# A change to a kernel

A Trainium2 kernel in raw Bass. Each change is traced through the code before it is run; then its result is given, and at the end why.

## The inputs

From the reference program:

~~~python
kernel_name = 'mk_macaron_d2_jaxref_r8_04b47e'
~~~

The reference program's inputs, by name, type and shape:

~~~text
L0_attn_x: float32 [8, 1024, 128]
L0_attn_W_in: float32 [128, 512]
L0_attn_conv_w: float32 [256, 1, 4]
L0_attn_W_x: float32 [256, 32]
L0_attn_W_dt: float32 [16, 256]
L0_attn_b_dt: float32 [256]
L0_attn_W_Bp: float32 [16, 256]
L0_attn_D_param: float32 [256]
L0_attn_W_out: float32 [256, 128]
L0_ffn_ln_w: float32 [128]
L0_ffn_Wg: float32 [128, 8]
L0_ffn_bg: float32 [8]
L0_ffn_W1a: float32 [8, 128, 512]
L0_ffn_b1a: float32 [8, 512]
L0_ffn_W1b: float32 [8, 128, 512]
L0_ffn_b1b: float32 [8, 512]
L0_ffn_W2: float32 [8, 512, 128]
L0_ffn_b2: float32 [8, 128]
L1_attn_in_proj_w: float32 [512, 128]
L1_attn_conv_w: float32 [256, 1, 4]
L1_attn_conv_b: float32 [256]
L1_attn_x_proj_w: float32 [192, 64]
L1_attn_dt_proj_w: float32 [256, 16]
L1_attn_dt_proj_b: float32 [256]
L1_attn_A_log: float32 [256, 16]
L1_attn_Dskip: float32 [256]
L1_attn_out_proj_w: float32 [128, 256]
L1_ffn_router_w: float32 [8, 128]
L1_ffn_w1: float32 [8, 128, 512]
L1_ffn_w2: float32 [8, 512, 128]
~~~

## The kernel

This version passes the check below. Parts that the changes do not touch are left out, as marked.

~~~python
import numpy as np
import concourse.bass as bass
from concourse import mybir
from contextlib import ExitStack, contextmanager
F32 = mybir.dt.float32
BF16 = mybir.dt.bfloat16
I32 = mybir.dt.int32
ALU = mybir.AluOpType
ACT = mybir.ActivationFunctionType
AX = mybir.AxisListType
P = 128
D = 128
SEQS = 8
SEQ = 1024
TOK = SEQS * SEQ
# ... lines 16 to 28 left out
HALVES = INNER // P
CONV = 4
def wait(eng, sem, value):
    if isinstance(value, int) and value <= 0:
        return
    eng.wait_ge(sem, value)
# ... lines 35 to 50 left out
def chain(eng, sem):
    count = [0]
    def link(ins):
        count[0] += 1
        ins.then_inc(sem, 1)
        eng.wait_ge(sem, count[0])
# ... lines 57 to 59 left out
    before = nc.snapshot_sems()
# ... lines 61 to 108 left out
def row_statistics(nc, c, tag, mean, rstd, rms, loads):
    with ExitStack() as ctx:
# ... lines 111 to 122 left out
        def _(dve):
# ... lines 124 to 129 left out
            link(nc.vector.tensor_tensor(dif[:, :], stats[:, :, 1], stats[:, :, 4], ALU.subtract))
# ... lines 131 to 143 left out
def moe(nc, c, tag, gated, w, gather):
# ... lines 145 to 148 left out
    with ExitStack() as ctx:
        def sb(name, shape, dt=F32):
            return ctx.enter_context(nc.sbuf_tensor(f"{tag}_{name}", shape, dt))
        def sem(name):
            return nc.alloc_semaphore(f"{tag}_{name}")
# ... lines 154 to 160 left out
        w_loaded = sem("w_loaded")
        gate_loaded = sem("gate_loaded")
# ... lines 163 to 179 left out
        with ExitStack() as rc:
# ... lines 181 to 241 left out
            def _(dve):
                link = chain(dve, dve_step)
                dve.wait_ge(gate_loaded, 48 if gated else 16)
                def centre(g, slot):
# ... lines 246 to 250 left out
                    for k in range(GRP):
                        t = g * GRP + k
                        if gated:
                            nc.vector.scalar_tensor_tensor(
                                out=xc[:, slot % 2, k:k + 1, :], in0=c.x[:, at(t), :], scalar=mean[:, at(t)],
                                in1=ln_w[:, :].unsqueeze(1), op0=ALU.subtract, op1=ALU.mult).then_inc(centred, 1)
                        else:
                            nc.vector.tensor_scalar(xs[:, slot, k:k + 1, :], c.x[:, at(t), :], mean[:, at(t)],
                                                    rstd[:, at(t)], ALU.subtract, ALU.mult).then_inc(xs_ready, 1)
# ... lines 260 to 272 left out
                else:
                    link(nc.vector.tensor_copy(L[:, :, :], lps3))
                    link(nc.vector.tensor_reduce(m[0][:, :], L[:, :, :], AX.X, ALU.max))
                    nc.vector.tensor_tensor(t8[:, :, :], L[:, :, :],
                                            m[0][:, :].unsqueeze(2).to_broadcast([P, NT, E]),
                                            ALU.subtract).then_inc(logits_shifted, 1)
# ... lines 279 to 296 left out
                if gated:
                    nc.vector.tensor_tensor(ind[:, :], m[1][:, :], m[0][:, :], ALU.subtract).then_inc(logits_shifted, 1)
# ... lines 299 to 314 left out
                link(nc.vector.tensor_tensor(u8[:, :, :], t8[:, :, :], tot3, ALU.subtract))
# ... lines 316 to 326 left out
                link(nc.vector.tensor_tensor(run_base[:, :], run_end[:, :], cnt[:, :], ALU.subtract))
                for k in range(2):
# ... lines 329 to 342 left out
                    link(nc.vector.tensor_scalar(ind[:, :], ind[:, :], c.drop_row[:, 0:1], None, ALU.subtract))
# ... lines 344 to 346 left out
                for k in range(2):
# ... lines 348 to 351 left out
                    link(nc.vector.tensor_tensor(low[k][:, :], low[k][:, :], high[k][:, :], ALU.subtract))
# ... lines 353 to 726 left out
class Combined:
    TILES = SEQ // P
    LINKS = 7
    def __init__(self, nc, c, tag, sb, got):
# ... lines 731 to 738 left out
        def sem(name):
            return nc.alloc_semaphore(f"{tag}_{name}")
        self.index_staged, self.begun, self.gathered = sem("index_staged"), sem("get_begun"), sem("gathered")
        self.added, self.stat_step, self.link_step = sem("added"), sem("stat_step"), sem("stat_link")
        self.var_ready, self.root_ready, self.summed = sem("var_ready"), sem("root_ready"), sem("summed")
# ... lines 744 to 758 left out
    def add(self, dve, s):
# ... lines 760 to 773 left out
        self.link(dve, s, 0, nc.vector.tensor_tensor(dif, stats[:, :, 1], stats[:, :, 4], ALU.subtract))
# ... lines 775 to 787 left out
def gated_scan(nc, c, tag, w):
    NS = 16
    HC = SEQ // 512
    PAIR = 2 * NS
    with ExitStack() as ctx:
        def sb(name, shape, dt=F32):
            return ctx.enter_context(nc.sbuf_tensor(f"{tag}_{name}", shape, dt))
        def sem(name):
            return nc.alloc_semaphore(f"{tag}_{name}")
# ... lines 797 to 817 left out
        loaded, cleared = sem("loaded"), sem("cleared")
        xn_ready, xpad_ready, conv_step, conv_ready = sem("xn_ready"), sem("xpad_ready"), sem("conv_step"), sem("conv_ready")
        u_ready, exp_ready, log_ready, soft_step = sem("u_ready"), sem("exp_ready"), sem("log_ready"), sem("soft_step")
        scanned, y_ready, y_gated = sem("scanned"), sem("y_ready"), sem("y_gated")
# ... lines 822 to 824 left out
        full = {r: [sem(f"{r}{i}_full") for i in range(n)] for r, (n, _) in ROLES.items()}
        free = {r: [sem(f"{r}{i}_free") for i in range(n)] for r, (n, _) in ROLES.items()}
# ... lines 827 to 837 left out
        def turns(eng, turn):
            turn(0, 0, True, False)
            turn(1, 1, False, False)
            with eng.Fori(1, (SEQS - 2) // 2) as i:
                turn(i * 2, 0, False, False)
                turn(i * 2 + 1, 1, False, False)
            turn(SEQS - 2, 0, False, False)
            turn(SEQS - 1, 1, False, True)
        def has(s):
            return not isinstance(s, int) or s < SEQS
# ... lines 848 to 863 left out
        def _(pool):
# ... lines 865 to 882 left out
            gate(SEQS - 1, 1)
        @block.tensor
        def _(pe):
# ... lines 886 to 902 left out
            def middle(s, slot):
                pe.wait_ge(u_ready, s * HALVES + HALVES)
# ... lines 905 to 942 left out
            project_out(SEQS - 1)
        @block.scalar
        def _(act):
# ... lines 946 to 955 left out
            def projected(s, slot):
                wait(act, conv_ready, s * HALVES)
                wait(act, u_ready, s * HALVES)
# ... lines 959 to 972 left out
                for m in range(HALVES):
                    act.wait_ge(conv_ready, s * HALVES + m + 1)
                    nc.scalar.activation(u[slot][:, m, :], conv[:, m, :], ACT.Silu).then_inc(u_ready, 1)
# ... lines 976 to 1002 left out
        def _(dve):
            dve.wait_ge(loaded, LOADS)
            def normalise(s):
# ... lines 1006 to 1008 left out
                for j in range(SEQ // P):
                    t = s * (SEQ // P) + j
                    nc.vector.tensor_scalar(xn[:, j:j + 1, :], c.x[:, at(t), :], mean[:, at(t)], rstd[:, at(t)],
                                            ALU.subtract, ALU.mult).then_inc(xn_ready, 1)
# ... lines 1013 to 1061 left out
            def add_out(s):
                for g in range(2):
                    use = Use("out", s, g)
                    use.read(dve)
                    t = s * 2 + g
                    nc.vector.tensor_tensor(c.x[:, at(t, GRP), :], c.x[:, at(t, GRP), :],
                                            use.ps[:, :].rearrange("p (j d) -> p j d", j=GRP), ALU.add).then_inc(use.free, 1)
            def turn(s, slot, first, last):
                if not last:
                    normalise(s + 1)
                if not first:
                    scan(s - 1, 1 - slot)
                middle(s, slot)
                if not last:
                    convolve(s + 1)
                if not first:
                    add_out(s - 1)
                if has(s + 2):
                    combined.add(dve, s + 2)
            combined.add(dve, 0)
            normalise(0)
            combined.add(dve, 1)
            convolve(0)
            turns(dve, turn)
            scan(SEQS - 1, 1)
            add_out(SEQS - 1)
def selective_scan(nc, c, tag, w):
    NS = 16
    HC = SEQ // 512
    TILES = SEQ // P
    ALLN = HALVES * NS
    PAIR = 2 * NS
    RING = 3
    STEPS = SEQS * ALLN
    with ExitStack() as ctx:
        def sb(name, shape, dt=F32):
            return ctx.enter_context(nc.sbuf_tensor(f"{tag}_{name}", shape, dt))
        def sem(name):
            return nc.alloc_semaphore(f"{tag}_{name}")
        def ps(name, width):
            return ctx.enter_context(nc.psum_tensor(f"{tag}_{name}", [P, width], F32))
        bc_rows = nc.dram_tensor(f"{tag}_bc_rows", [2, HALVES, 2, 2, NS, SEQ], F32, kind="Internal").ap()
        w_z = sb("w_z", [D, INNER])
        w_conv = sb("w_conv", [D, CONV, INNER])
        w_out = sb("w_out", [P, HALVES, D])
        w_xd = sb("w_xd", [P, HALVES, 3, 2, NS])
        w_dt = sb("w_dt", [PAIR, HALVES, P])
        d_skip = sb("d_skip", [P, HALVES])
        dt_b = sb("dt_b", [P, HALVES])
        conv_b = sb("conv_b", [P, HALVES])
        minus_one = sb("minus_one", [P, 1])
        decay = sb("decay", [P, HALVES, NS])
        got = sb("got", [P, 2, TILES, D])
        index = sb("index", [P, 2, TILES], I32)
        stats = sb("stats", [P, TILES, 6])
        moments = sb("moments", [P, TILES, 2])
        rstd = sb("rstd", [P, TILES])
        spread = sb("spread", [P, TILES])
        minus_half = sb("minus_half", [P, TILES])
        shift = sb("shift", [P, TILES])
        xn = sb("xn", [P, TILES, D])
        xnT = sb("xnT", [D, CONV - 1 + SEQ])
        u = [sb(f"u{i}", [P, HALVES, SEQ]) for i in range(2)]
        z = sb("z", [P, HALVES, SEQ])
        y = sb("y", [P, HALVES, SEQ])
        xd = sb("xd", [3 * PAIR, HALVES, SEQ])
        delta = [sb(f"delta{i}", [P, HALVES, SEQ]) for i in range(2)]
        du = [sb(f"du{i}", [P, HALVES, SEQ]) for i in range(2)]
        e = sb("e", [P, HALVES, SEQ])
        e1 = sb("e1", [P, HALVES, SEQ])
        taps = e[:, :, :].rearrange("p h t -> p (h t)")[:, 0:CONV * INNER].rearrange("p (k i) -> p k i", k=CONV)
        w_u = e1[:, 0, 0:INNER]
        B_row = [sb(f"B_row{i}", [P, SEQ]) for i in range(RING)]
        C_row = [sb(f"C_row{i}", [P, SEQ]) for i in range(RING)]
        dBu = [sb(f"dBu{i}", [P, SEQ]) for i in range(RING)]
        prod = [sb(f"prod{i}", [P, SEQ]) for i in range(2)]
        dA = [ps(f"dA{i}", SEQ) for i in range(2)]
        y_ps = ps("y_ps", SEQ)
        banks = [ps(f"bank{i}", 512) for i in range(2)]
        loaded, cleared, conv_taps, decay_ready = sem("loaded"), sem("cleared"), sem("conv_taps"), sem("decay_ready")
# ... lines 1142 to 1148 stand in the diff
        prod_used, y_ready, y_gated = sem("prod_used"), sem("y_ready"), sem("y_gated")
        full = [sem(f"bank{i}_full") for i in range(2)]
        free = [sem(f"bank{i}_free") for i in range(2)]
        order = []
        for s in range(-1, SEQS + 1):
            t = s + 1
            if s >= 1:
                order += [("out", s - 1, g) for g in range(2)]
            if 0 <= s < SEQS:
                order += [("z", s, k) for k in range(HALVES * HC)]
            if t < SEQS:
                order += [("turned", t, g) for g in range(2)]
                for role in ("conv", "xd", "dt"):
                    order += [(role, t, k) for k in range(HALVES * HC)]
        place = {key: i for i, key in enumerate(order)}
        class Use:
            def __init__(self, role, s, k):
                i = place[role, s, k]
                self.before = i // 2
                self.ps, self.full, self.free = banks[i % 2], full[i % 2], free[i % 2]
            def fill(self, pe):
                wait(pe, self.free, self.before)
            def read(self, eng):
                eng.wait_ge(self.full, self.before + 1)
            def taken(self, eng):
                eng.wait_ge(self.free, self.before + 1)
        def windows(step, slot, step_last=False):
            for s in range(-1, SEQS + 1):
                for i in range(ALLN):
                    if 0 <= s < SEQS and not step_last:
                        step(s * ALLN + i)
                    slot(s, s + 1 if s + 1 < SEQS else None, i)
                    if 0 <= s < SEQS and step_last:
                        step(s * ALLN + i)
        def half_of(q):
            return q // NS % HALVES, q % NS
        LOADS = 16 * (4 + 4 + 2 * 2 * HALVES)
        block = ctx.enter_context(nc.Block())
        @block.sync
        def _(sp):
            def load(dst, src, **kw):
                sp.dma_start(dst, src, **kw).then_inc(loaded, 16)
            load(w_u, w["w_in"][:, 0:INNER])
            load(w_z[:, :], w["w_in"][:, INNER:2 * INNER])
            load(w_out[:, :, :], w["w_out"].rearrange("(h p) d -> p h d", p=P))
            load(taps, w["taps"].rearrange("(a k) i -> a k i", a=1).to_broadcast([P, CONV, INNER]))
            load(d_skip[:, :], w["d_skip"].rearrange("(h p) -> p h", p=P), allow_slow_non_contiguous=True)
            load(dt_b[:, :], w["dt_b"].rearrange("(h p) -> p h", p=P), allow_slow_non_contiguous=True)
            load(conv_b[:, :], w["conv_b"].rearrange("(h p) -> p h", p=P), allow_slow_non_contiguous=True)
            load(decay[:, :, :], w["a_log"].rearrange("(h p) n -> p h n", p=P))
            sp.wait_ge(cleared, 5)
            for h in range(HALVES):
                for j in range(2):
                    head, rows = 2 * h + j, at(j, P // 2)
                    load(w_xd[rows, h, :, j, :], w["w_x"][:, head, :].rearrange("d (k n) -> d k n", k=3))
                    load(w_dt[at(j, NS), h, rows], w["w_dt"][:, head, :])
            def load_B(q):
                if q >= STEPS:
                    return
                h, n = half_of(q)
                wait(sp, dBu_ready, q - RING + 1)
                for j in range(2):
                    sp.dma_start(B_row[q % RING][at(j, P // 2), :],
                                 bc_rows[q // ALLN % 2, h, 0, j, n:n + 1, :].to_broadcast([P // 2, SEQ])
                                 ).then_inc(B_loaded[q % RING], 16)
            def load_C(q):
                if q >= STEPS:
                    return
                h, n = half_of(q)
                wait(sp, prod_ready, q - RING + 1)
                for j in range(2):
                    sp.dma_start(C_row[q % RING][at(j, P // 2), :],
                                 bc_rows[q // ALLN % 2, h, 1, j, n:n + 1, :].to_broadcast([P // 2, SEQ])
                                 ).then_inc(C_loaded[q % RING], 16)
            def step(q):
                load_B(q + RING + 2)
                load_C(q + RING)
            def slot(s, t, i):
                if t is not None and i == 22:
                    for k in (2, 3):
                        Use("xd", t, k).taken(sp)
                    wait(sp, prod_ready, (t - 1) * ALLN)
                    for h in range(HALVES):
                        sp.dma_start(bc_rows[t % 2, h, :, :, :, :].rearrange("k j n t -> (k j n) t"),
                                     xd[PAIR:3 * PAIR, h, :]).then_inc(bc_stored, 16)
                if t is not None and i == 25:
                    sp.wait_ge(bc_stored, t * 32 + 32)
                    if t == 0:
                        for q in range(RING):
                            load_B(q)
                            load_C(q)
                if s == -1 and i == ALLN - 1:
                    for q in range(RING, RING + 2):
                        load_B(q)
            sp.wait_ge(loaded, LOADS)
            windows(step, slot)
        @block.gpsimd
        def _(pool):
            nc.gpsimd.memset(xnT[:, 0:CONV - 1], 0.0).then_inc(cleared, 1)
            nc.gpsimd.memset(w_xd[:, :, :, :, :], 0.0).then_inc(cleared, 1)
            nc.gpsimd.memset(w_dt[:, :, :], 0.0).then_inc(cleared, 1)
            nc.gpsimd.memset(minus_one[:, :], -1.0).then_inc(cleared, 1)
            nc.gpsimd.memset(minus_half[:, :], -0.5).then_inc(cleared, 1)
            def stage_index(t):
                wait(pool, gathered, t * 16 * 2 * TILES)
                for k in range(2):
                    nc.gpsimd.tensor_copy(index[:, k, :], c.get_i[k][:, at(t, TILES)]).then_inc(index_staged, 1)
                pool.wait_ge(index_staged, t * 2 + 2)
            def gather(t, i):
                k, j = i // TILES, i % TILES
                wait(pool, added, (t - 1) * 2 * TILES + i + 1)
                pool.indirect_dma_start(got[:, k, j, :], None, c.rows_out,
                                        bass.IndirectOffsetOnAxis(index[:, k, j:j + 1], 0)).then_inc(gathered, 16)
            def take_root(t):
                pool.wait_ge(spread_ready, t * 2 + 2)
# ... lines 1264 to 1286 stand in the diff
                nc.gpsimd.tensor_tensor(y[:, h, :], y[:, h, :], z[:, h, :], ALU.mult).then_inc(y_gated, 1)
            def input_of(q):
                if q >= STEPS:
# ... lines 1290 to 1296 stand in the diff
            def step(q):
                input_of(q + 2)
            def slot(s, t, i):
                if s >= 1 and i == 1:
                    gate(s - 1, 1)
                if 0 <= s < SEQS and i == 17:
                    gate(s, 0)
                if t is not None and t + 1 < SEQS:
                    if i == 4:
                        stage_index(t + 1)
                    if 5 <= i < 5 + 2 * TILES:
# ... lines 1308 to 1317 stand in the diff
            pool.wait_ge(cleared, 5)
            stage_index(0)
            for i in range(2 * TILES):
                gather(0, i)
            windows(step, slot)
        @block.tensor
        def _(pe):
            def reduce(q):
                h, n = half_of(q)
                if n == 0:
                    wait(pe, y_ready, q // NS)
                pe.wait_ge(prod_ready, q + 1)
                for cc in range(HC):
                    ins = nc.tensor.matmul(y_ps[:, at(cc, 512)], c.ident[:, :], prod[q % 2][:, at(cc, 512)],
                                           start=(n == 0), stop=(n == NS - 1))
                ins.then_inc(prod_used, 1)
            def project_out(s, g, part):
                use = Use("out", s, g)
                if part == 0:
                    pe.wait_ge(y_gated, s * HALVES + HALVES)
                    use.fill(pe)
                for j in range(2 * part, 2 * part + 2):
                    for h in range(HALVES):
                        ins = nc.tensor.matmul(use.ps[:, at(j, P)], y[:, h, at(g * GRP + j, P)], w_out[:, h, :],
                                               start=(h == 0), stop=(h == HALVES - 1))
                if part == 1:
                    ins.then_inc(use.full, 1)
            def project_z(s, k):
                use = Use("z", s, k)
                use.fill(pe)
                nc.tensor.matmul(use.ps[:, :], w_z[:, at(k // HC, P)], xnT[:, CONV - 1 + k % HC * 512:CONV - 1 + (k % HC + 1) * 512],
                                 start=True, stop=True).then_inc(use.full, 1)
            def turn_rows(t, g):
                use = Use("turned", t, g)
                pe.wait_ge(xn_ready, t * TILES + (g + 1) * GRP)
                use.fill(pe)
                for k in range(GRP):
                    ins = nc.tensor.transpose(use.ps[:, at(k, P)], xn[:, g * GRP + k, :], c.ident[:, :])
                ins.then_inc(use.full, 1)
            def convolve(t, k, part):
                use = Use("conv", t, k)
                m, cc = k // HC, k % HC
                if part == 0:
                    for g in range(2):
                        Use("turned", t, g).taken(pe)
                    use.fill(pe)
                for tap in range(2 * part, 2 * part + 2):
                    ins = nc.tensor.matmul(use.ps[:, :], w_conv[:, tap, at(m, P)], xnT[:, cc * 512 + tap:cc * 512 + tap + 512],
                                           start=(tap == 0), stop=(tap == CONV - 1))
                if part == 1:
                    ins.then_inc(use.full, 1)
            def project_x(t, k):
                use = Use("xd", t, k)
                h, cc = k // HC, k % HC
                pe.wait_ge(u_ready, t + 1)
                use.fill(pe)
                nc.tensor.matmul(use.ps[0:3 * PAIR, :], w_xd[:, h, :, :, :].rearrange("p k j n -> p (k j n)"),
                                 u[t % 2][:, h, at(cc, 512)], start=True, stop=True).then_inc(use.full, 1)
            def project_dt(t, k):
                use = Use("dt", t, k)
                h, cc = k // HC, k % HC
                Use("xd", t, k).taken(pe)
                use.fill(pe)
                nc.tensor.matmul(use.ps[:, :], w_dt[:, h, :], xd[0:PAIR, h, at(cc, 512)],
                                 start=True, stop=True).then_inc(use.full, 1)
            def slot(s, t, i):
                if s >= 1 and 3 <= i < 7:
                    project_out(s - 1, (i - 3) // 2, (i - 3) % 2)
                if 0 <= s < SEQS and 7 <= i < 9:
                    for k in range(2 * (i - 7), 2 * (i - 7) + 2):
                        project_z(s, k)
                if t is not None:
                    if i == 9:
                        for g in range(2):
                            turn_rows(t, g)
                    if 10 <= i < 18:
                        convolve(t, (i - 10) // 2, (i - 10) % 2)
                    if 19 <= i < 21:
                        for k in range(2 * (i - 19), 2 * (i - 19) + 2):
                            project_x(t, k)
                    if 21 <= i < 23:
                        for k in range(2 * (i - 21), 2 * (i - 21) + 2):
                            project_dt(t, k)
            pe.wait_ge(loaded, LOADS)
            pe.wait_ge(cleared, 5)
            pe.wait_ge(conv_taps, CONV)
            windows(reduce, slot, step_last=True)
        @block.scalar
        def _(act):
            def decay_of(q):
# ... lines 1408 to 1414 stand in the diff
            def normalise(t):
                act.wait_ge(norm_step, t * 2 + 2)
                if t > 0:
                    Use("turned", t - 1, 1).read(act)
                for j in range(TILES):
                    nc.scalar.activation(xn[:, j:j + 1, :], c.x[:, at(t * TILES + j), :], ACT.Identity,
                                         scale=rstd[:, j:j + 1], bias=shift[:, j:j + 1]).then_inc(xn_ready, 1)
            def rows_turned(t, g):
                use = Use("turned", t, g)
                use.read(act)
                nc.scalar.copy(xnT[:, CONV - 1 + g * 512:CONV - 1 + (g + 1) * 512], use.ps[:, :]).then_inc(use.free, 1)
            def convolved(t, k):
                use = Use("conv", t, k)
                use.read(act)
                wait(act, y_ready, (t - 1) * HALVES)
                nc.scalar.activation(u[t % 2][:, k // HC, at(k % HC, 512)], use.ps[:, :], ACT.Identity,
                                     bias=conv_b[:, k // HC:k // HC + 1]).then_inc(use.free, 1)
            def gate_copy(s, k):
                use = Use("z", s, k)
                use.read(act)
                wait(act, y_gated, s * HALVES)
                nc.scalar.copy(z[:, k // HC, at(k % HC, 512)], use.ps[:, :]).then_inc(use.free, 1)
            def silu_z(s):
                for k in (2, 3):
                    Use("z", s, k).taken(act)
                nc.scalar.activation(z[:, :, :], z[:, :, :], ACT.Silu).then_inc(z_ready, 1)
            def silu_u(t):
                for k in (2, 3):
                    Use("conv", t, k).taken(act)
                nc.scalar.activation(u[t % 2][:, :, :], u[t % 2][:, :, :], ACT.Silu).then_inc(u_ready, 1)
            def x_projected(t, k):
                use = Use("xd", t, k)
                use.read(act)
                if t > 0:
                    last = Use("dt", t - 1, HALVES * HC - 1)
                    last.read(act)
                    act.wait_ge(bc_stored, t * 32)
                nc.scalar.copy(xd[:, k // HC, at(k % HC, 512)], use.ps[0:3 * PAIR, :]).then_inc(use.free, 1)
            def dt_projected(t, k):
# ... lines 1454 to 1460 stand in the diff
                                     bias=dt_b[:, h:h + 1]).then_inc(use.free, 1)
            def exponent(t, h):
                act.wait_ge(abs_done, t * 4 + h * 2 + 2)
                nc.scalar.activation(e[:, h, :], e[:, h, :], ACT.Exp, scale=-1.0).then_inc(soft_act, 1)
                act.wait_ge(soft_act, t * 6 + h * 2 + 1)
                nc.scalar.activation(e1[:, h, :], e[:, h, :], ACT.Identity, bias=1.0).then_inc(soft_act, 1)
            def logarithm(t):
                act.wait_ge(soft_act, t * 6 + 4)
                wait(act, dBu_ready, (t - 1) * ALLN)
                nc.scalar.activation(du[t % 2][:, :, :], e1[:, :, :], ACT.Ln).then_inc(soft_act, 1)
                act.wait_ge(soft_act, t * 6 + 5)
                for k in (2, 3):
                    Use("dt", t, k).taken(act)
                nc.scalar.activation(e1[:, :, :], e1[:, :, :], ACT.Identity, bias=minus_one[:, :]).then_inc(soft_act, 1)
            def step(q):
                decay_of(q + 1)
            def slot(s, t, i):
                if t is not None:
                    if i == 8:
                        normalise(t)
                if 0 <= s < SEQS:
                    if 7 <= i < 9:
                        for k in range(2 * (i - 7), 2 * (i - 7) + 2):
                            gate_copy(s, k)
                    if i == 14:
                        silu_z(s)
                if t is not None:
                    if i == 9:
                        for g in range(2):
                            rows_turned(t, g)
                    if 10 <= i < 18 and i % 2 == 1:
                        convolved(t, (i - 10) // 2)
                    if i == 18:
                        silu_u(t)
                    if 19 <= i < 21:
                        for k in range(2 * (i - 19), 2 * (i - 19) + 2):
                            x_projected(t, k)
                    if 21 <= i < 23:
                        for k in range(2 * (i - 21), 2 * (i - 21) + 2):
                            dt_projected(t, k)
                    if 23 <= i < 25:
                        exponent(t, i - 23)
                    if i == 25:
                        logarithm(t)
                if s == -1 and i == ALLN - 1:
                    decay_of(0)
            act.wait_ge(loaded, LOADS)
            act.wait_ge(cleared, 5)
            nc.scalar.activation(decay[:, :, :], decay[:, :, :], ACT.Exp).then_inc(decay_ready, 1)
            act.wait_ge(decay_ready, 1)
            nc.scalar.mul(decay[:, :, :], decay[:, :, :], -1.0).then_inc(decay_ready, 1)
            act.wait_ge(decay_ready, 2)
            windows(step, slot)
        @block.vector
        def _(dve):
            def combine(t, i):
                k = i // TILES
                j = i % TILES
                dve.wait_ge(gathered, (t * 2 * TILES + 2 * TILES) * 16)
                if k == 1:
                    dve.wait_ge(added, t * 2 * TILES + j + 1)
                row = t * TILES + j
                nc.vector.scalar_tensor_tensor(
                    out=c.x[:, at(row), :], in0=got[:, k, j, :].unsqueeze(1), scalar=c.weight[k][:, at(row)],
                    in1=c.x[:, at(row), :], op0=ALU.mult, op1=ALU.add).then_inc(added, 1)
            def statistics(t):
                dve.wait_ge(added, (t + 1) * 2 * TILES)
                for j in range(TILES):
                    nc.vector.bn_stats(stats[:, j:j + 1, :], c.x[:, at(t * TILES + j), :]).then_inc(stat_done, 1)
            def scales(t):
                dve.wait_ge(stat_done, (t + 1) * TILES)
                wait(dve, xn_ready, t * TILES)
                for j in range(TILES):
                    nc.vector.bn_aggr(moments[:, j, :], stats[:, j, :]).then_inc(moments_done, 1)
# ... lines 1535 to 1540 stand in the diff
                rows = at(s * 2 + g, GRP)
                nc.vector.tensor_tensor(c.x[:, rows, :], c.x[:, rows, :],
                                        use.ps[:, :].rearrange("p (j d) -> p j d", j=GRP), ALU.add).then_inc(use.free, 1)
            def finish(s, h):
                dve.wait_ge(prod_used, s * ALLN + h * NS + NS)
                if s > 0:
                    for g in range(2):
                        Use("out", s - 1, g).read(dve)
                nc.vector.scalar_tensor_tensor(out=y[:, h, :], in0=u[s % 2][:, h, :], scalar=d_skip[:, h:h + 1],
                                               in1=y_ps[:, :], op0=ALU.mult, op1=ALU.add).then_inc(y_ready, 1)
            def step(q):
                h, n = half_of(q)
                dve.wait_ge(dA_ready, q + 1)
                dve.wait_ge(dBu_ready, q + 1)
                nc.vector.tensor_tensor_scan(dA[q % 2][:, :], dA[q % 2][:, :], dBu[q % RING][:, :], 0.0,
                                             ALU.mult, ALU.add).then_inc(scanned, 1)
                if n == 0 and q > 0:
                    finish((q - 1) // ALLN, half_of(q - 1)[0])
                dve.wait_ge(scanned, q + 1)
                dve.wait_ge(C_loaded[q % RING], (q // RING + 1) * 32)
                wait(dve, prod_used, q - 1)
                nc.vector.tensor_tensor(prod[q % 2][:, :], dA[q % 2][:, :], C_row[q % RING][:, :],
                                        ALU.mult).then_inc(prod_ready, 1)
            def slot(s, t, i):
                if s == SEQS and i == 0:
                    finish(SEQS - 1, HALVES - 1)
                if t is not None:
                    if i < 4:
                        for k in range(4 * i, 4 * i + 4):
                            combine(t, k)
                    if i == 4:
# ... lines 1572 to 1577 stand in the diff
            for tap in range(CONV):
                nc.vector.tensor_tensor(w_conv[:, tap, :], w_u, taps[:, tap, :], ALU.mult).then_inc(conv_taps, 1)
            windows(step, slot)
def store_result(nc, c, out):
    with ExitStack() as ctx:
        stored = nc.alloc_semaphore("stored")
        block = ctx.enter_context(nc.Block())
        o_v = out.rearrange("b s d -> (b s) d").rearrange("(j p) d -> p j d", p=P)
        @block.sync
        def _(sp):
            for q in range(4):
                sp.dma_start(o_v[:, at(q, NT // 4), :], c.x[:, at(q, NT // 4), :]).then_inc(stored, 16)
            sp.wait_ge(stored, 64)
def program(nc, a, out, stages=range(6)):
    with ExitStack() as ctx:
        def sb(name, shape, dt=F32):
            return ctx.enter_context(nc.sbuf_tensor(name, shape, dt))
        c = Core()
        c.x = sb("x_res", [P, NT, D])
        c.ident = sb("ident", [P, P])
        c.before = sb("before", [P, P], BF16)
        c.ones_bf = sb("ones_bf", [P, P], BF16)
        c.ones_f = sb("ones_f", [P, NT])
        c.weight = [sb(f"weight{k}", [P, NT]) for k in range(2)]
        c.get_i = [sb(f"get{k}", [P, NT], I32) for k in range(2)]
        c.expert_id = sb("expert_id", [P, NT, E])
        c.drop_row = sb("drop_row", [P, 1])
        c.block_row = sb("block_row", [P, NBLK + 2])
        c.low = sb("low", [P, P])
        c.high = sb("high", [P, ROWS // P])
        c.token = sb("token", [P, NT])
        c.rows_in = nc.dram_tensor("rows_in", [TOK, D], F32, kind="Internal").ap()
        c.rows_out = nc.dram_tensor("rows_out", [ROWS, D], F32, kind="Internal").ap()
        load_and_constants(nc, c, a["L0_attn_x"])
        def moe0(tag, gather):
            w = {"gate": a["L0_ffn_Wg"], "gate_b": a["L0_ffn_bg"], "ln_w": a["L0_ffn_ln_w"],
                 "up": [(a["L0_ffn_W1a"].rearrange("e d f -> d e f"), 0, F),
                        (a["L0_ffn_W1b"].rearrange("e d f -> d e f"), F, F)],
                 "down": [a["L0_ffn_W2"][:, at(k, P), :].rearrange("e f d -> f e d") for k in range(FC)],
                 "b1a": a["L0_ffn_b1a"], "b1b": a["L0_ffn_b1b"], "b2": a["L0_ffn_b2"],
                 "n_loads": 2 + FC + 2 * FC + 1}
            moe(nc, c, tag, True, w, gather)
        def moe1(tag, gather):
            w = {"gate": a["L1_ffn_router_w"].rearrange("e d -> d e"),
                 "up": [(a["L1_ffn_w1"].rearrange("e d f -> d e f"), 0, F)],
                 "down": [a["L1_ffn_w2"][:, at(k, P), :].rearrange("e f d -> f e d") for k in range(FC)],
                 "n_loads": 1 + FC}
            moe(nc, c, tag, False, w, gather)
        def scan0(tag):
            gated_scan(nc, c, tag, {
                "w_in": a["L0_attn_W_in"], "w_out": a["L0_attn_W_out"], "conv_w": a["L0_attn_conv_w"],
                "d_skip": a["L0_attn_D_param"], "dt_b": a["L0_attn_b_dt"], "w_x": a["L0_attn_W_x"],
                "w_dt": a["L0_attn_W_dt"], "w_b": a["L0_attn_W_Bp"]})
        def scan1(tag):
            selective_scan(nc, c, tag, {
                "w_in": a["in_proj_T"], "w_out": a["out_proj_T"], "taps": a["conv_taps"],
                "conv_b": a["L1_attn_conv_b"], "d_skip": a["L1_attn_Dskip"], "dt_b": a["L1_attn_dt_proj_b"],
                "a_log": a["L1_attn_A_log"], "w_x": a["x_proj_T"], "w_dt": a["dt_proj_T"]})
        steps = [lambda: moe0("m0", False), lambda: scan0("s0"), lambda: moe0("m1", True),
                 lambda: moe1("m2", False), lambda: scan1("s1"), lambda: moe1("m3", True)]
        for s in stages:
            with layer_semaphores(nc):
                steps[s]()
        store_result(nc, c, out)
def laid_out(inputs):
    a = {k: np.ascontiguousarray(v) for k, v in inputs.items()}
    a["in_proj_T"] = np.ascontiguousarray(a["L1_attn_in_proj_w"].T)
    a["out_proj_T"] = np.ascontiguousarray(a["L1_attn_out_proj_w"].T)
    a["conv_taps"] = np.ascontiguousarray(a["L1_attn_conv_w"][:, 0, :].T)
    a["x_proj_T"] = np.ascontiguousarray(a["L1_attn_x_proj_w"].reshape(4, 48, 64).transpose(2, 0, 1))
    a["dt_proj_T"] = np.ascontiguousarray(a["L1_attn_dt_proj_w"].reshape(4, 64, 16).transpose(2, 0, 1))
    for name in ("L1_attn_in_proj_w", "L1_attn_out_proj_w", "L1_attn_x_proj_w", "L1_attn_dt_proj_w",
                 "L1_attn_conv_w"):
        del a[name]
    return a
def kernel(**inputs):
    import concourse.bacc as bacc
    from concourse.bass_utils import run_bass_kernel_spmd
    nc = bacc.Bacc("TRN2", target_bir_lowering=False, num_devices=1)
    arrays = laid_out(inputs)
    aps = {k: nc.dram_tensor(f"in_{k}", v.shape, mybir.dt.from_np(v.dtype), kind="ExternalInput").ap()
           for k, v in arrays.items()}
    out = nc.dram_tensor("out_x", (SEQS, SEQ, D), F32, kind="ExternalOutput").ap()
# ... lines 1661 to 1663 left out
~~~

## The check

Each version is built for the chip and then run in the instruction-level simulator with its race detector on. The run must end, and the outputs must be finite and agree with the reference within bounds. A version can fail by a data race, a semaphore race, a deadlock, NaN or inf, wrong values, a read of memory that it has not written, or a refusal by the build. The simulator fills memory that was never written with NaN and refuses most reads of bytes that still belong to an earlier tile.

## Change 1, to the kernel above

~~~diff
--- before.py
+++ after.py
@@ -1142,7 +1142,7 @@
         index_staged, gathered, added, stat_done = sem("index_staged"), sem("gathered"), sem("added"), sem("stat_done")
         moments_done, norm_step, xn_ready, abs_done = sem("moments_done"), sem("norm_step"), sem("xn_ready"), sem("abs_done")
         spread_ready, u_ready, z_ready = sem("spread_ready"), sem("u_ready"), sem("z_ready")
-        bc_stored, soft_act, soft_pool = sem("bc_stored"), sem("soft_act"), sem("soft_pool")
+        bc_stored, soft_act, soft_sum, du_ready = sem("bc_stored"), sem("soft_act"), sem("soft_sum"), sem("du_ready")
         B_loaded = [sem(f"B_loaded{i}") for i in range(RING)]
         C_loaded = [sem(f"C_loaded{i}") for i in range(RING)]
         dA_ready, dBu_ready, scanned, prod_ready = sem("dA_ready"), sem("dBu_ready"), sem("scanned"), sem("prod_ready")
@@ -1264,23 +1264,11 @@
                 nc.gpsimd.tensor_tensor(rstd[:, :], spread[:, :], minus_half[:, :], ALU.pow).then_inc(norm_step, 1)
                 pool.wait_ge(norm_step, t * 2 + 1)
                 nc.gpsimd.tensor_tensor(shift[:, :], shift[:, :], rstd[:, :], ALU.mult).then_inc(norm_step, 1)
-            def soften(t, h, i):
-                done = t * 4 * HALVES + 4 * h
-                if i == 0:
-                    pool.wait_ge(soft_act, t * 6 + 6)
-                    nc.gpsimd.tensor_tensor(e[:, h, :], e[:, h, :], e1[:, h, :], ALU.subtract).then_inc(soft_pool, 1)
-                elif i == 1:
-                    pool.wait_ge(soft_pool, done + 1)
-                    nc.gpsimd.tensor_tensor(e[:, h, :], e[:, h, :], du[t % 2][:, h, :], ALU.add).then_inc(soft_pool, 1)
-                elif i == 2:
-                    pool.wait_ge(soft_pool, done + 2)
-                    nc.gpsimd.tensor_tensor(delta[t % 2][:, h, :], delta[t % 2][:, h, :], e[:, h, :],
-                                            ALU.add).then_inc(soft_pool, 1)
-                else:
-                    pool.wait_ge(soft_pool, done + 3)
-                    pool.wait_ge(u_ready, t + 1)
-                    nc.gpsimd.tensor_tensor(du[t % 2][:, h, :], delta[t % 2][:, h, :], u[t % 2][:, h, :],
-                                            ALU.mult).then_inc(soft_pool, 1)
+            def inputs(t, h):
+                pool.wait_ge(soft_sum, t * 3 * HALVES + 3 * h + 3)
+                pool.wait_ge(u_ready, t + 1)
+                nc.gpsimd.tensor_tensor(du[t % 2][:, h, :], delta[t % 2][:, h, :], u[t % 2][:, h, :],
+                                        ALU.mult).then_inc(du_ready, 1)
             def gate(s, h):
                 pool.wait_ge(y_ready, s * HALVES + h + 1)
                 pool.wait_ge(z_ready, s + 1)
@@ -1290,7 +1278,7 @@
                     return
                 s, (h, n) = q // ALLN, half_of(q)
                 pool.wait_ge(B_loaded[q % RING], (q // RING + 1) * 32)
-                pool.wait_ge(soft_pool, s * 4 * HALVES + 4 * h + 4)
+                pool.wait_ge(du_ready, s * HALVES + h + 1)
                 wait(pool, scanned, q - RING + 1)
                 nc.gpsimd.tensor_tensor(dBu[q % RING][:, :], du[s % 2][:, h, :], B_row[q % RING][:, :],
                                         ALU.mult).then_inc(dBu_ready, 1)
@@ -1308,10 +1296,10 @@
                         gather(t + 1, i - 5)
                 if t is not None and i == 7:
                     take_root(t)
-                if 0 <= s < SEQS and i in (0, 2):
-                    soften(s, 1, 2 + i // 2)
-                if t is not None and i >= ALLN - 6:
-                    soften(t, (i - (ALLN - 6)) // 4, (i - (ALLN - 6)) % 4)
+                if 0 <= s < SEQS and i == 1:
+                    inputs(s, 1)
+                if t is not None and i == ALLN - 2:
+                    inputs(t, 0)
                 if s == -1 and i == ALLN - 1:
                     input_of(0)
                     input_of(1)
@@ -1408,7 +1396,7 @@
                 if q >= STEPS:
                     return
                 s, (h, n) = q // ALLN, half_of(q)
-                act.wait_ge(soft_pool, s * 4 * HALVES + 4 * h + 3)
+                act.wait_ge(soft_sum, s * 3 * HALVES + 3 * h + 3)
                 wait(act, prod_ready, q - 1)
                 nc.scalar.activation(dA[q % 2][:, :], delta[s % 2][:, h, :], ACT.Exp,
                                      scale=decay[:, h, n:n + 1]).then_inc(dA_ready, 1)
@@ -1454,7 +1442,7 @@
                 use = Use("dt", t, k)
                 use.read(act)
                 h, cc = k // HC, k % HC
-                wait(act, soft_pool, t * 4 * HALVES)
+                wait(act, du_ready, t * HALVES)
                 wait(act, dA_ready, (t - 1) * ALLN)
                 nc.scalar.activation(e[:, h, at(cc, 512)], use.ps[:, :], ACT.Abs, bias=dt_b[:, h:h + 1]).then_inc(abs_done, 1)
                 nc.scalar.activation(delta[t % 2][:, h, at(cc, 512)], use.ps[:, :], ACT.Relu,
@@ -1535,6 +1523,18 @@
                 dve.wait_ge(moments_done, (t + 1) * TILES)
                 nc.vector.tensor_scalar(spread[:, :], moments[:, :, 1], LN_EPS, None, ALU.add).then_inc(spread_ready, 1)
                 nc.vector.tensor_scalar(shift[:, :], moments[:, :, 0], -1.0, None, ALU.mult).then_inc(spread_ready, 1)
+            def soften(t, h, i):
+                done = t * 3 * HALVES + 3 * h
+                if i == 0:
+                    dve.wait_ge(soft_act, t * 6 + 6)
+                    nc.vector.tensor_tensor(e[:, h, :], e[:, h, :], e1[:, h, :], ALU.subtract).then_inc(soft_sum, 1)
+                elif i == 1:
+                    dve.wait_ge(soft_sum, done + 1)
+                    nc.vector.tensor_tensor(e[:, h, :], e[:, h, :], du[t % 2][:, h, :], ALU.add).then_inc(soft_sum, 1)
+                else:
+                    dve.wait_ge(soft_sum, done + 2)
+                    nc.vector.tensor_tensor(delta[t % 2][:, h, :], delta[t % 2][:, h, :], e[:, h, :],
+                                            ALU.add).then_inc(soft_sum, 1)
             def add_out(s, g):
                 use = Use("out", s, g)
                 use.read(dve)
@@ -1572,6 +1572,8 @@
                         statistics(t)
                     if i == 6:
                         scales(t)
+                if t is not None and i >= ALLN - 6:
+                    soften(t, (i - (ALLN - 6)) // 3, (i - (ALLN - 6)) % 3)
                 if s >= 1 and i in (5, 8):
                     add_out(s - 1, (5, 8).index(i))
             dve.wait_ge(loaded, LOADS)
~~~

### Trace

1. The diff, in order.
- Semaphores: `soft_pool` goes; `soft_sum` and `du_ready` come.
- Pool `soften` (four parts per half) becomes `inputs(t, h)`, which has only the last product: `du[t % 2]` from `delta` and `u`.
- `input_of` waits on `du_ready >= s * HALVES + h + 1` instead of `soft_pool`.
- Pool slots: `inputs(s, 1)` at i == 1, `inputs(t, 0)` at i == `ALLN - 2`. Before, `soften(s, 1, 2..3)` at 0 and 2, and `soften(t, ...)` from `ALLN - 6`.
- Scalar `decay_of` waits on `soft_sum`.
- Scalar `dt_projected` waits on `du_ready >= t * HALVES`.
- Vector gains `soften` with three parts per half (`e`, `e1`, `du`, `delta`), placed at i >= `ALLN - 6`.

2. Constants. The weights are laid out as four heads, and `head = 2 * h + j` with j in 0..1, so HALVES = 2. NS = 16 gives ALLN = 32, `ALLN - 6` = 26 and `ALLN - 2` = 30. For STEPS, 8 * 32 = 256.

3. Counts of `soft_sum`. Vector slots 26, 27, 28 do h = 0 parts 0, 1, 2; slots 29, 30, 31 do h = 1. Each part increments once, so there are six per t. `done = t * 3 * HALVES + 3 * h`: for t = 1, h = 1 it is 9, and part 1 waits for 10, part 2 for 11. `inputs(1, 1)` waits for 6 + 3 + 3 = 12. For t = 7, h = 1 the last value is 48. The counts fit, and one engine makes all the increments.

4. Do the Vector parts read finished bytes? `dve.wait_ge(soft_act, t * 6 + 6)` covers two increments per `exponent` for two halves plus two in `logarithm`. The last Identity on `e1` comes after `Use("dt", t, k).taken(act)` for k = 2, 3. Those counts include the earlier uses of both banks, so all four Relu writes into `delta` have completed. `e`, `e1`, `du` and `delta` are therefore complete when part 0 starts, and parts 1 and 2 wait on the preceding `soft_sum`.

5. Operands of the Vector parts. All are F32 tiles in SBUF starting at partition 0, written in place at identical addresses. No PSUM is involved and nothing new is allocated except a semaphore. The instruction is legal.

6. Removed waits: is `e` free when `dt_projected(t, k)` rewrites it? `wait(act, du_ready, t * HALVES)` asks for both `inputs(t-1, ...)`. The second of these waits for `soft_sum` = 6t, which is after the last Vector read of `e`. `exponent(t)` rewrites `e1` later, behind `abs_done`, so the same chain covers it.

7. Is `du[t % 2]` free when `logarithm(t)` writes it? It waits for `dBu_ready >= (t - 1) * ALLN`, so every product of sequence t-2 has read it. `inputs` rewrites it only after `soft_sum` part 2, which is after Vector's read in part 1. That ordering stands.

8. `u[t % 2]` in `inputs`: `pool.wait_ge(u_ready, t + 1)` orders the read after `silu_u(t)`. The next writer, `convolved(t + 2)`, waits for `y_ready >= (t + 1) * 2`, which depends on dBu and hence on `du_ready`.

9. Now the Pool queue in order. `windows(step, slot)` there has `step_last` False, so at each i `step(s * ALLN + i)` is issued before `slot(s, t, i)`. `step(q)` is `input_of(q + 2)`. The question is whether each `inputs` is issued before the first `input_of` that waits for it.

10. Window s = -1: no steps run. Slot 30 issues `inputs(0, 0)`, waiting for `soft_sum` 3 and giving `du_ready` = 1. Slot 31 issues `input_of(0)` and `input_of(1)`, which need `du_ready` >= 1. These close.

11. Window s = 0, start. Steps 0 and 1 run `input_of(2)` and `input_of(3)`, needing 1. Slot 1 then runs `gate` (skipped, since s >= 1 is false) and `inputs(0, 1)`, giving `du_ready` = 2. Step 14 runs `input_of(16)`, half 1, needing 2. This is early enough.

12. Window s = 0, end. Step 29 runs `input_of(31)`, needing 2. At i = 30, step(30) runs `input_of(32)`. There `s, (h, n) = q // ALLN, half_of(q)` gives s = 1, h = 0, n = 0, and 32 is below 256, so the early return does not apply. The wait is `pool.wait_ge(du_ready, s * HALVES + h + 1)`, that is `du_ready >= 3`.

13. Who gives the third increment? Only `inputs` increments `du_ready`, and it lives on Pool alone. Its third call is `inputs(1, 0)`, from `if t is not None and i == ALLN - 2`, in slot(0, 1, 30). That slot is issued after step(30) on the same queue. The wait stands in front of the instruction that satisfies it. In the version before, `soften(t, 0, 3)` fell at i = 29, one slot ahead of step(30), so the matching wait could be met.

14. Can anything release it? Pool's sequencer stops at the wait; the Trainium skill gives GpSimd a strict FIFO queue, so the later product cannot overtake. No other engine increments `du_ready`. Vector then stops at step(32) on `dBu_ready >= 33`, and Tensor and Scalar stop behind `prod_ready`.

15. Other places. `decay_of(32)` on Scalar at step 31 needs `soft_sum >= 9`, supplied by Vector slot 28, so that side is free of a cycle. The `take_root` and `input_of` lines in the diff's gaps do not alter the order in step 12.

16. Forecast: memory ordering and counts should hold, but Pool waits for its own later instruction at the end of the first real window of the selective scan. The stop is independent of timing and no race was found ahead of it, so a deadlock should be met first.

Verdict before the run: it deadlocks (chance of passing: 2 in 100).

### Result

The version deadlocked.

~~~text
DeadlockException: Deadlock detected!
simulate(): machine quiescent with 8 timeline(s) still parked — deadlock:
  Core 0: PL waits for an instruction of its own.
  The program has branches, so an instruction said to be still to come may never run.
  Core 0: PL is stuck at I-11934 (EventSemaphore, just before kernel.py:1283): s1_du_ready (Sem121) is 2 and must be >= 3. PL I-11938 (TensorTensor, kernel.py:1270) would add 1, but comes 3 instructions after this wait, on the same engine; 13 more instructions would add to it.
  Core 0: PE is stuck at I-13516 (EventSemaphore, just before kernel.py:1319): s1_y_ready (Sem133) is 1 and must be >= 2. DVE I-16682 (TensorScalarPtr, kernel.py:1549) would add 1, but comes 1 instruction after I-16680, where DVE is stuck; 14 more instructions would add to it.
  Core 0: DVE is stuck at I-16680 (TensorScalarPtr, kernel.py:1555): s1_dBu_ready (Sem129) is 32 and must be >= 33. PL I-11935 (TensorTensor, kernel.py:1283) would add 1, but comes 1 instruction after I-11934, where PL is stuck; 223 more instructions would add to it.
  Core 0: ACT is stuck at I-15051 (Activation, kernel.py:1401): s1_prod_ready (Sem131) is 32 and must be >= 33. DVE I-16686 (TensorTensor, kernel.py:1562) would add 1, but comes 3 instructions after I-16680, where DVE is stuck; 223 more instructions would add to it.
  Core 0: SP is stuck at I-10228 (DMACopy, kernel.py:1211): s1_dBu_ready (Sem129) is 32 and must be >= 33. PL I-11935 (TensorTensor, kernel.py:1283) woul
~~~

## Trying a fix

Step 13 holds. The message's s1_du_ready, 2 where 3 is needed, is PL's wait in `input_of(32)` at step(30); the add at kernel.py:1270, three instructions later, is `inputs(1, 0)` in slot 30. The fault is `i == ALLN - 2`; slot 29 is the last one before that wait.

~~~diff
--- before.py
+++ after.py
@@ -1299,5 +1299,5 @@
                 if 0 <= s < SEQS and i == 1:
                     inputs(s, 1)
-                if t is not None and i == ALLN - 2:
+                if t is not None and i == ALLN - 3:
                     inputs(t, 0)
                 if s == -1 and i == ALLN - 1:
~~~

At slot 29 the product stands before step(30). Its wait, `soft_sum >= 6t + 3`, is met by Vector's slot 28, which needs only `dBu` products that Pool has already issued, so no new cycle appears. Counts, order of `du_ready` and `inputs(s, 1)` before step 14 stay sound. The remaining risk is a race or a second stop that the first hid, since the run reached only the first real window. Chance of passing: 91 in 100.

The patched version passed the check.

The run confirms that with `inputs(t, 0)` at slot 29 the kernel ends and passes, so no second stop or race shows behind the first; the patched version was not run on a chip. The reasoning before the run said too much with "needs only `dBu` products": Vector's slot 28 also stands behind other waits, such as `soft_act >= 6t + 6` and, through Scalar's `dt_projected`, `du_ready >= t * HALVES`. What these need from Pool is issued before slot 29 as well, so there is still no cycle. It cures the fault: the increment now stands before the wait in Pool's queue. The change is kept whole, no wait is added, and the other call, `inputs(s, 1)`, needs no mending.

## Why change 1 failed

The rule is program order within one queue: an instruction placed behind a wait cannot be what satisfies it. The order of the two instructions comes from the order of calls in `windows`, and the Trainium skill calls the GpSimd queue strict FIFO, so a chip would hang too. Before the change, the four-part `soften(t, 0, ...)` ended at i = 29, one slot ahead of the first look-ahead step of the next sequence.

The trace in hindsight. The forecast was right, by the real cause. Steps 12 and 13 decided it, and they hold.

Step 14 is false in part: "Tensor and Scalar stop behind `prod_ready`". Scalar does, but Tensor stops earlier in `reduce(32)`, at `wait(pe, y_ready, q // NS)`. The increment it lacks is in Vector's `finish`, issued after the stuck scan.

Step 2 inferred HALVES = 2, since the value of INNER is left out; the counts in the message agree with it. The pass of the patched version shows no checker fault in the `e`, `du` and `delta` ordering of steps 4, 6 and 7.

To carry over. When a producer and the wait on it share one engine's queue, and a look-ahead step is issued before the slot of the same index, check that the producer's slot comes before the step of the first consumer at the crossing to the next sequence. Recheck this whenever a multi-part stage is shortened and moved to a new slot.
